# Performer linear attention, Gelu feed-forward and gated channel-mix block in fp32

A Trainium2 kernel in raw Bass, and a series of changes to it. Each change is traced through the code, then its result is given.

Three passes are printed, `keys_pass`, `attend_pass` and `feed_forward_pass`, and they exchange intermediates through internal DRAM tensors such as `xT_d`, `kv_d` and `z_d`. Each works on groups of 256 rows, and every engine walks a fixed job list (in the first two passes a shared `HEAD` and then a per-engine body whose entries carry a lead in groups). In `keys_pass` the Tensor engine transposes the normalised rows into the PSUM tensor `turn`, half a group at a time; Activation rounds each half into `xT.hi`, the Vector engine subtracts to get `xT.lo` and then raises `turn.free`. The Pool adds the two parts into `xT_whole`, which SP stores to `xT_d`. Within a pass, all ordering between engines is by hand-counted semaphores, and the helper `wait` drops any wait whose value is zero or less.

## The inputs

The reference program's inputs, by name, type and shape:

~~~text
L0_attn_x: float32 [8, 1024, 512]
L0_attn_wq: float32 [512, 16, 32]
L0_attn_wk: float32 [512, 16, 32]
L0_attn_wv: float32 [512, 16, 32]
L0_attn_wo: float32 [512, 512]
L0_attn_omega: float32 [128, 32]
L0_attn_ln1_g: float32 [512]
L0_attn_ln1_b: float32 [512]
L0_attn_w1: float32 [512, 2048]
L0_attn_b1: float32 [2048]
L0_attn_w2: float32 [2048, 512]
L0_attn_b2: float32 [512]
L0_attn_ln2_g: float32 [512]
L0_attn_ln2_b: float32 [512]
L0_ffn_W_r: float32 [512, 512]
L0_ffn_W_k: float32 [512, 512]
L0_ffn_W_v: float32 [512, 512]
L0_ffn_mu_r: float32 [512]
L0_ffn_mu_k: float32 [512]
~~~

## The kernel

This version passes the check below. Parts that the changes do not touch are left out, as marked.

~~~python
import concourse.bass as bass
from concourse import mybir
from contextlib import ExitStack
FP32 = mybir.dt.float32
FP32R = mybir.dt.float32r
ALU = mybir.AluOpType
ACT = mybir.ActivationFunctionType
AX = mybir.AxisListType
P = 128
D = 512
H = 16
KD = D // H
M = 128
FF = 2048
NC = D // P
HC = P // KD
FC = FF // P
TG = 2
GT = TG * P
W = D
USCALE = float(KD) ** -0.25
FLOOR = 1e-6 * float(M) ** 0.5
EPS0, EPS1 = 1e-5, 1e-6
TERMS = ((0, 0), (0, 1), (1, 0))
class Scope:
    def __init__(self, nc, name):
        self.nc, self.name, self.sems = nc, name, []
    def sbuf_tensor(self, name, shape, dt):
        return self.nc.sbuf_tensor(self.name + name, shape, dt)
    def psum_tensor(self, name, shape, dt):
        return self.nc.psum_tensor(self.name + name, shape, dt)
    def sem(self, name):
        self.sems.append(self.nc.alloc_semaphore(self.name + name))
        return self.sems[-1]
# ... lines 35 to 38 left out
class Bank:
    def __init__(self, mem, ctx, name):
        self.t = ctx.enter_context(mem.psum_tensor(name, [P, W], FP32))
        self.full = mem.sem(name + "_full")
        self.free = mem.sem(name + "_free")
class Pair:
    def __init__(self, mem, ctx, name, shape):
        self.hi = ctx.enter_context(mem.sbuf_tensor(name + "_hi", shape, FP32R))
        self.lo = ctx.enter_context(mem.sbuf_tensor(name + "_lo", shape, FP32R))
    def __getitem__(self, key):
        return (self.hi[key], self.lo[key])
def f32(ap):
    return ap.bitcast(FP32)
def wait(eng, sem, value):
    if isinstance(value, int) and value <= 0:
        return
    eng.wait_ge(sem, value)
def wait_alone(eng, sem, value, passed):
    wait(eng, sem, value)
    eng.sem_inc(passed, 1)
def product(pe, out, stationary, moving, start, stop):
# ... lines 60 to 62 left out
    return last
def halves(bank):
    return bank.t[:, :].rearrange("p (a n) -> p a n", a=2)
def by_head(bank):
    return bank[:, :].rearrange("p (h k) -> p h k", h=H)
def by_group(dram):
    return dram.rearrange("(g t p) d -> g p t d", t=TG, p=P)
def row_on_all(vector, n):
    return vector.rearrange("(a n) -> a n", a=1).broadcast_to([P, n])
# ... lines 72 to 76 left out
def split_weights(mem, ctx, name, weights, stages, banks=(), ident=None):
# ... lines 78 to 111 left out
    def hi(act, part=every):
        for n, src, dst, fill, _ in steps:
# ... lines 114 to 117 left out
            else:
                act.wait_ge(turned_full, fill + 1)
            act.activation(dst[0], src, ACT.Copy).then_inc(rounded, 1)
    def lo(dve, part=every):
        for k, (n, src, dst, _, _) in enumerate(steps):
            if n not in part:
# ... lines 124 to 127 left out
class Norm:
    def __init__(self, mem, ctx, name, eps):
        def sb(n, shape):
            return ctx.enter_context(mem.sbuf_tensor(f"{name}_{n}", shape, FP32))
# ... lines 132 to 145 left out
    def reduce(self, dve, g, tiles):
# ... lines 147 to 152 left out
        dve.wait_ge(c, g * n + 4)
        dve.tensor_scalar(self.base[:, :], self.mv[:, :, 1], self.eps, None, ALU.add).then_inc(c, 1)
        dve.tensor_scalar(self.negmean[:, :], self.mv[:, :, 0], -1.0, None, ALU.mult).then_inc(c, 1)
    def invert(self, pool, g):
        pool.wait_ge(self.chain, g * 6 + 6)
        pool.wait_ge(self.root, g + 1)
        pool.tensor_tensor(self.rstd[:, :], self.base[:, :], self.power[:, :], ALU.pow).then_inc(self.root, 1)
        pool.wait_ge(self.root, g + 2)
        pool.tensor_tensor(self.shift[:, :], self.negmean[:, :], self.rstd[:, :], ALU.mult).then_inc(self.ready, 1)
def after(n, count):
    return (n + 1) & (count - 1)
def keys_pass(nc, x, wq, wk, wv, omega, xn_d, xT_d, u_d, kv_d, z_d, n_batches, groups_per_batch):
    G = n_batches * groups_per_batch
    GB = groups_per_batch
# ... lines 167 to 169 left out
    with ctx:
        def sb(name, shape, dt=FP32):
            return ctx.enter_context(mem.sbuf_tensor(name, shape, dt))
# ... lines 173 to 221 left out
            for c in range(0, NC, TG):
                halves_of.append((view[:, c:c + TG, :], w[n][:, c:c + TG, :], False))
        load_w, _, hi_w, lo_w, w_split, _ = split_weights(mem, ctx, "w1", halves_of, stages)
        n_w = len(halves_of)
        def matrix(n):
            return range(n * n_w // 3, (n + 1) * n_w // 3)
        def rows(j):
            return slice(j * KD, (j + 1) * KD)
        PE_BODY = [("proj", 0, 0), ("k", 0, 1), ("k", 1, 1), ("q", 0, 1), ("proj", 1, 0), ("turn_k", 0, 1),
                   ("q", 1, 1), ("v", 0, 1), ("turn_k", 1, 1), ("kv", 0, 0), ("v", 1, 1), ("kv", 1, 0), ("kv", 2, 0),
                   ("turn_x", 0, 2), ("kv", 3, 0), ("turn_x", 1, 2)]
        DVE_BODY = [("top", 0, 0), ("sq", 0, 1), ("pk", 0, 0), ("top", 1, 0), ("pk", 1, 0), ("turn_k", 0, 1),
                    ("pk", 2, 0), ("pk", 3, 0), ("pk", 4, 0), ("stats", 0, 2), ("pk", 5, 0), ("kv", 0, 0),
                    ("turn_k", 1, 1), ("pk", 6, 0), ("kv", 1, 0), ("pk", 7, 0), ("sq", 1, 1), ("kv", 2, 0),
                    ("turn_x", 0, 2), ("v_out", 0, 1), ("kv", 3, 0), ("turn_x", 1, 2), ("v_out", 1, 1)]
        ACT_BODY = [("k", 0, 1), ("exp", 0, 0), ("exp", 1, 0), ("exp", 2, 0), ("exp", 3, 0), ("hi", 0, 0),
                    ("k", 1, 1), ("hi", 1, 0), ("q", 0, 1), ("hi", 2, 0), ("turn_k", 0, 1), ("hi", 3, 0),
                    ("exp", 4, 0), ("hi", 4, 0), ("exp", 5, 0), ("q", 1, 1), ("hi", 5, 0), ("exp", 6, 0),
                    ("turn_k", 1, 1), ("hi", 6, 0), ("exp", 7, 0), ("hi", 7, 0), ("norm", 0, 2), ("turn_x", 0, 2),
                    ("v_out", 0, 1), ("turn_x", 1, 2), ("v_out", 1, 1)]
        POOL_BODY = [("z", 0, 0), ("z", 1, 0), ("z", 2, 0), ("z", 3, 0), ("stats", 0, 2), ("z", 4, 0),
                     ("whole", 0, 1), ("z", 5, 0), ("z", 6, 0), ("z", 7, 0)]
        SP_BODY = [("x", 0, 2), ("whole", 0, 1), ("q", 1, 1), ("norm", 0, 2), ("sums", 0, 0)]
        HEAD = [("x", 0, 0), ("stats", 0, 0), ("norm", 0, 0), ("turn_x", 0, 0), ("turn_x", 1, 0), ("x", 0, 1),
                ("whole", 0, 0), ("weights", 0, 0), ("weights", 1, 0), ("k", 0, 0), ("weights", 2, 0), ("k", 1, 0),
                ("stats", 0, 1), ("sq", 0, 0), ("q", 0, 0), ("norm", 0, 1), ("sq", 1, 0), ("q", 1, 0),
                ("turn_k", 0, 0), ("turn_k", 1, 0), ("v", 0, 0), ("v_out", 0, 0), ("v", 1, 0), ("v_out", 1, 0),
                ("turn_x", 0, 1), ("turn_x", 1, 1)]
        def run(eng, do, order):
            def body(g, b, i):
                for job, n, lead in order:
                    if isinstance(g, int) and g + lead >= G:
                        continue
                    if job == "sums" and i != GB - 1:
                        continue
                    do(job, n, g + lead, b, (i + lead) % GB)
            for job, n, g in HEAD:
                do(job, n, g, 0, g)
            for b in range(n_batches):
                for i in range(GB):
                    body(b * GB + i, b, i)
        block = ctx.enter_context(nc.Block())
        @block.sync
        def _(sp):
            for j in range(HC):
                sp.dma_start(om4[:, j * KD:(j + 1) * KD], omega).then_inc(omega_loaded, 16)
            def do(job, n, g, b, i):
                if job == "x":
                    wait(sp, xn_ready, TG * g)
                    sp.dma_start(xin[:, :, :], x_g[g]).then_inc(x_loaded, 16)
                    if isinstance(g, int) and g == 0:
                        load_w(sp)
                if job == "norm":
                    sp.wait_ge(xn_ready, TG * g + TG)
                    sp.dma_start(xn_g[g], xn[:, :, :]).then_inc(xn_stored, 16)
                if job == "whole":
                    wait_alone(sp, xT_whole_ready, g + 1, sp_passed)
                    sp.dma_start(xT_d[g], xT_whole[:, :, :]).then_inc(xT_stored, 16)
                if job == "q" and n == 1:
                    for t in range(TG):
                        sp.wait_ge(dense[t].free, 3 * g + 2)
                    sp.dma_start(u_g[g], uq[:, :, :]).then_inc(u_stored, 16)
                if job == "sums":
                    wait_alone(sp, z_added[1], NC * g + NC, sp_passed)
                    wait_alone(sp, kv.free, NC * g + NC, sp_passed)
                    sp.dma_start(z_d[b], z_sum[:, :, :]).then_inc(sums_stored, 16)
                    own = kv_sum[:, :, :].rearrange("p n (q a m) -> p (n q) a m", q=2, a=2)
                    for a in range(2):
                        half = slice(a * 2 * KD, (a + 1) * 2 * KD)
                        sp.dma_start(kv_d[b][half, :, :], own[half, :, a, :]).then_inc(sums_stored, 16)
            run(sp, do, SP_BODY)
            sp.wait_ge(xn_stored, 16 * G)
            sp.wait_ge(xT_stored, 16 * G)
            sp.wait_ge(u_stored, 16 * G)
            sp.wait_ge(sums_stored, 48 * n_batches)
        @block.gpsimd
        def _(pool):
            make_identity(pool, ident, ident_made)
            norm.init(pool)
            def do(job, n, g, b, i):
                if job == "stats":
                    norm.invert(pool, g)
                if job == "whole":
                    pool.wait_ge(turn.free, 4 * g + 2)
                    wait(pool, xT_stored, 16 * g)
                    pool.tensor_tensor(xT_whole[:, :, :], f32(xT.hi[:, :, :]), f32(xT.lo[:, :, :]), ALU.add)\
                        .then_inc(xT_whole_ready, 1)
                if job == "z":
                    t, c = n // NC, n % NC
                    if i == 0 and t == 0:
                        if c == 0:
                            wait(pool, sums_stored, b * 48)
                        wait_alone(pool, e_ready[t], NC * g + c + 1, pool_passed)
                        pool.tensor_copy(z_sum[:, c, :], e[t][:, c, :]).then_inc(z_added[t], 1)
                    else:
                        wait(pool, z_added[1 - t], NC * (g + t - 1) + c + 1)
                        pool.wait_ge(e_ready[t], NC * g + c + 1)
                        pool.tensor_tensor(z_sum[:, c, :], z_sum[:, c, :], e[t][:, c, :], ALU.add)\
                            .then_inc(z_added[t], 1)
            run(pool, do, POOL_BODY)
        @block.scalar
        def _(act):
            act.wait_ge(omega_turned, 1)
            act.activation(omT.hi[:, :], kv.t[:, 0:M], ACT.Copy).then_inc(omega_rounded, 1)
            def do(job, n, g, b, i):
                if job == "weights":
                    hi_w(act, matrix(n))
                if job == "norm":
                    act.wait_ge(norm.ready, g + 1)
                    wait(act, turn.full, 4 * g - 2)
                    wait(act, xn_stored, 16 * g)
                    for t in range(TG):
                        act.activation(xn[:, t, :], xin[:, t, :], ACT.Identity, bias=norm.shift[:, t:t + 1],
                                       scale=norm.rstd[:, t:t + 1]).then_inc(xn_ready, 1)
                if job == "turn_x":
                    wait(act, xT_whole_ready, g)
                    act.wait_ge(turn.full, 4 * g + n + 1)
                    for t in range(TG):
                        wait(act, dense[t].full, 3 * g)
                    act.activation(xT.hi[:, 2 * n:2 * n + 2, :], halves(turn), ACT.Copy).then_inc(xT_hi, 1)
                if job == "q":
                    act.wait_ge(dense[n].full, 3 * g + 2)
                    wait(act, u_stored, 16 * g)
                    act.activation(uq[:, n, :], dense[n].t[:, :], ACT.Copy, scale=USCALE).then_inc(dense[n].free, 1)
                if job == "k":
                    act.wait_ge(dense[n].full, 3 * g + 1)
                    wait(act, turn.full, 4 * g)
                    wait(act, sq_ready[n], g)
                    act.activation(uk[:, n, :], dense[n].t[:, :], ACT.Copy, scale=USCALE)
                    act.activation(squares[n][:, :], dense[n].t[:, :], ACT.Square, scale=USCALE)\
                        .then_inc(dense[n].free, 1)
                if job == "v_out":
                    act.wait_ge(dense[n].full, 3 * g + 3)
                    wait(act, kv.full, NC * (g - 1))
                    act.activation(v_part[i % 2][:, n, :, 0, :], by_head(dense[n].t), ACT.Copy).then_inc(v_hi, 1)
                if job == "turn_k":
                    for j in range(HC):
                        wait(act, feat[j].full, TG * g)
                    act.wait_ge(turn.full, 4 * g + 3 + n)
                    act.activation(kT.hi[:, 2 * n:2 * n + 2, :], halves(turn), ACT.Copy).then_inc(kT_hi, 1)
                if job == "exp":
                    t, c = n // NC, n % NC
# ... lines 364 to 374 left out
                if job == "hi":
                    t, c = n // NC, n % NC
                    wait(act, kv.full, NC * (g - 1) + c + 1)
                    act.wait_ge(e_ready[t], NC * g + c + 1)
                    act.activation(pk[t].hi[:, c, :], e[t][:, c, :], ACT.Copy, bias=FLOOR).then_inc(pk_hi[t], 1)
            run(act, do, ACT_BODY)
        @block.vector
        def _(dve):
            dve.wait_ge(omega_rounded, 1)
            dve.tensor_tensor(omT.lo[:, :], kv.t[:, 0:M], f32(omT.hi[:, :]), ALU.subtract).then_inc(omega_ready, 1)
            def do(job, n, g, b, i):
                if job == "weights":
# ... lines 387 to 391 left out
                if job == "turn_x":
                    dve.wait_ge(xT_hi, 2 * g + n + 1)
                    dve.tensor_tensor(xT.lo[:, 2 * n:2 * n + 2, :], halves(turn),
                                      f32(xT.hi[:, 2 * n:2 * n + 2, :]), ALU.subtract).then_inc(turn.free, 1)
                if job == "v_out":
                    dve.wait_ge(v_hi, TG * g + n + 1)
# ... lines 398 to 403 left out
                if job == "sq":
                    dve.wait_ge(dense[n].free, 3 * g + 1)
                    wait(dve, below_ready, TG * (g - 1) + n + 1)
                    dve.tensor_reduce(sq[:, n, :], squares[n][:, :].rearrange("p (h k) -> p h k", h=H), AX.X,
                                      ALU.add).then_inc(sq_ready[n], 1)
                if job == "top":
                    t = TG * g + n
# ... lines 411 to 425 left out
                if job == "kv":
# ... lines 427 to 429 left out
                    wait(dve, kv.free, NC * (g - 1) + n + 1)
                    if i == 0:
                        dve.tensor_copy(kv_sum[:, n, :], kv.t[:, :]).then_inc(kv.free, 1)
                    else:
                        dve.tensor_tensor(kv_sum[:, n, :], kv.t[:, :], kv_sum[:, n, :], ALU.add).then_inc(kv.free, 1)
            run(dve, do, DVE_BODY)
        @block.tensor
        def _(pe):
            pe.wait_ge(omega_loaded, 16 * HC)
            pe.wait_ge(ident_made, 2)
            pe.transpose(kv.t[:, 0:P], om4[:, :], ident[:, :]).then_inc(omega_turned, 1)
            pe.wait_ge(omega_ready, 1)
            def do(job, n, g, b, i):
                if job in ("turn_x", "turn_k"):
                    src, fill = (xn, 4 * g + n) if job == "turn_x" else (uk, 4 * g + 2 + n)
                    if job == "turn_x":
                        pe.wait_ge(xn_ready, TG * g + TG)
                    else:
                        for t in range(TG):
                            pe.wait_ge(dense[t].free, 3 * g + 1)
                    wait(pe, turn.free, fill)
                    for c in range(2):
                        for t in range(TG):
                            last = pe.transpose(turn.t[:, c * GT + t * P:c * GT + (t + 1) * P],
                                                src[:, t, (2 * n + c) * P:(2 * n + c + 1) * P], ident[:, :])
                    last.then_inc(turn.full, 1)
                if job in ("q", "k", "v"):
                    k = "kqv".index(job)
                    if isinstance(g, int) and g == 0:
                        pe.wait_ge(w_split, (k + 1) * (n_w // 3))
                    pe.wait_ge(turn.free, 4 * g + 2)
                    wait(pe, dense[n].free, 3 * g + k)
                    for c in range(NC):
                        last = product(pe, dense[n].t[:, :], xT[:, c, n * P:(n + 1) * P], w[job][:, c, :],
                                       start=c == 0, stop=c == NC - 1)
                    last.then_inc(dense[n].full, 1)
                if job == "proj":
                    pe.wait_ge(turn.free, 4 * g + 4)
                    wait(pe, e_ready[1 - n], NC * g + NC if n == 1 else NC * g)
                    for c in range(NC):
                        for k, (x_, y_) in enumerate(TERMS):
                            for j in range(HC):
                                last = pe.matmul(feat[j].t[:, c * M:(c + 1) * M],
                                                 kT[rows(j), c, n * P:(n + 1) * P][x_], omT[rows(j), :][y_],
                                                 start=k == 0, stop=k == 2)
                                if c == NC - 1 and k == 2:
                                    last.then_inc(feat[j].full, 1)
                if job == "kv":
                    wait(pe, kv.free, NC * g + n)
                    for t in range(TG):
                        pe.wait_ge(dense[t].free, 3 * g + 3)
                        pe.wait_ge(pk_ready[t], NC * g + n + 1)
                    for q in range(2):
                        cols = slice(q * 2 * M, (q + 1) * 2 * M)
                        for t in range(TG):
                            for s in range(2):
                                last = pe.matmul(kv.t[:, cols], v[i % 2][:, t, (2 * n + q) * P:(2 * n + q + 1) * P],
                                                 pk[t][:, n, cols][s], start=t == 0 and s == 0,
                                                 stop=t == TG - 1 and s == 1)
                    last.then_inc(kv.full, 1)
            run(pe, do, PE_BODY)
    mem.end()
def attend_pass(nc, wo, omega, ln1_g, ln1_b, w_r, w_k, w_v, mu_r, mu_k, xn_d, xT_d, u_d, kv_d, z_d, y_d, r_d,
                den_d, rden_d, n_batches, groups_per_batch):
    G = n_batches * groups_per_batch
    GB = groups_per_batch
    S = GB * GT
# ... lines 497 to 499 left out
    with ctx:
        def sb(name, shape, dt=FP32):
            return ctx.enter_context(mem.sbuf_tensor(name, shape, dt))
# ... lines 503 to 540 left out
        turn = ctx.enter_context(mem.psum_tensor("turn", [P, W], FP32))
# ... lines 542 to 591 left out
        PE_BODY = [("max", 0, 0), ("z", 0, 0), ("num", 3, -1), ("k", 0, 0), ("max", 1, 0), ("z", 1, 0), ("k", 1, 0),
# ... lines 593 to 595 left out
        DVE_BODY = [("top", 0, 0), ("top", 1, 0), ("z", 1, 0), ("below", 0, 0), ("recip", 0, -1), ("mix", 0, 1),
# ... lines 597 to 599 left out
        ACT_BODY = [("num", 3, -1), ("norm", 0, -2), ("k", 0, 0), ("z", 1, 0), ("k", 1, 0), ("below", 0, 0),
# ... lines 601 to 603 left out
        POOL_BODY = [("diff", 0, 1), ("k", 0, 0), ("norm", 0, -2), ("k", 1, 0), ("mix", 0, 1), ("oT", 0, -1),
                     ("mix", 1, 1), ("stats", 0, -1)]
        SP_BODY = [("load_x", 0, 1), ("z", 0, 0), ("den_store", 0, -1), ("den_load", 0, -1), ("z", 1, 0),
                   ("rden_store", 0, -1), ("xb", 0, -1), ("rep_load", 0, -1), ("store_y", 0, -2), ("store_r", 0, 0),
                   ("kv", 0, 0), ("sq", 1, 1)]
        HEAD = [("load_x", 0), ("weights", 0), ("diff", 0), ("weights", 1), ("mix", 0), ("weights", 2), ("turn_q", 0),
                ("weights", 3), ("turn_q", 1), ("weights", 4), ("sq", 0), ("weights", 5), ("mix", 1), ("weights", 6),
                ("sq", 1), ("weights", 7)]
        OF_BATCH = ("z", "kv")
# ... lines 613 to 629 left out
        def _(sp):
# ... lines 631 to 634 left out
            sp.wait_ge(carried, 1)
            sp.dma_start(xT[:, :, 1:1 + GT], xT_d[0]).then_inc(x_loaded, 16)
            load_w(sp, range(2, 3))
            sp.dma_start(z_in[:, :, :], z_d[0][:, 0:2, :]).then_inc(z_loaded, 16)
# ... lines 639 to 644 left out
            def do(job, n, g, b, i):
                if job == "sq" and n == 1:
                    sp.wait_ge(q_turned, 2 * g + 2)
                    wait_alone(sp, squared, TG * g + TG, sp_passed)
                    sp.dma_start(uq[:, :, :], u_g[after(g, G)]).then_inc(q_loaded, 16)
                if job == "load_x" and not (isinstance(g, int) and g == 0):
                    wait_alone(sp, carried, g + 1, sp_passed)
                    sp.dma_start(xT[:, :, 1:1 + GT], xT_d[g]).then_inc(x_loaded, 16)
                if job == "z" and n == 0:
                    wait_alone(sp, z_turned, 2 * b + 1, sp_passed)
                    sp.dma_start(z_in[:, :, :], z_d[b][:, 2:4, :]).then_inc(z_loaded, 16)
                if job == "z" and n == 1:
                    wait_alone(sp, z_turned, 2 * b + 2, sp_passed)
                    sp.dma_start(kv_in, kv_d[b]).then_inc(kv_loaded, 16)
                if job == "kv":
                    wait_alone(sp, kv_turned, b + 1, sp_passed)
                    sp.dma_start(z_in[:, :, :], z_d[after(b, n_batches)][:, 0:2, :]).then_inc(z_loaded, 16)
                if job == "den_store":
                    wait_alone(sp, num.free, NC * g + NC, sp_passed)
                    for pp in range(2):
                        row = pair_of(2 * pp)[1]
                        sp.dma_start(den_d[g][pp], raw[row:row + 2, :, pp * GT:(pp + 1) * GT]).then_inc(den_stored, 16)
                if job == "den_load":
                    wait_alone(sp, den_stored, 32 * g + 32, sp_passed)
                    wait(sp, rden_ready, g)
                    sp.dma_start(den[:, :], den_d[g].rearrange("s a c (q n) -> (s a c q) n", n=2 * KD // 2))\
                        .then_inc(den_loaded, 16)
                if job == "rden_store":
                    wait_alone(sp, rden_ready, g + 1, sp_passed)
                    sp.dma_start(rden_d[g].rearrange("s a c (q n) -> (s a c q) n", n=2 * KD // 2), rden[:, :])\
                        .then_inc(rden_stored, 16)
                if job == "rep_load":
                    wait_alone(sp, rden_stored, 16 * g + 16, sp_passed)
                    wait(sp, oT_ready, g)
                    for j in range(HC):
# ... lines 680 to 682 left out
                if job == "xb":
# ... lines 684 to 686 left out
                    if not (isinstance(g, int) and g == 0):
                        wait_alone(sp, wo_free[1], g, sp_passed)
                    sp.dma_start(xb[:, :, :], xn_g[g]).then_inc(xb_loaded, 16)
                if job == "store_r":
# ... lines 691 to 702 left out
        def _(pool):
# ... lines 704 to 709 left out
            pool.tensor_tensor(fold[:, :].rearrange("p (a k) -> p a k", a=2), parts[:, :, 0, :], parts[:, :, 1, :],
                               ALU.add).then_inc(ones_made, 1)
            for k, at in enumerate(j * (KD + 1) + s * H for j in range(HC) for s in range(2)):
                pool.wait_ge(mask_made, k + 1)
                pool.tensor_tensor(mask[:, :], mask[:, :], ident[:, at:at + HC * (NC - 1) + 1:HC], ALU.add)\
                    .then_inc(mask_made, 1)
            pool.memset(f32(kvz.hi[:, :, :, :]), 0.0).then_inc(kvz_cleared, 1)
            pool.memset(f32(kvz.lo[:, :, :, :]), 0.0).then_inc(kvz_cleared, 1)
            def do(job, n, g, b, i):
                if job == "diff":
                    pool.wait_ge(x_loaded, 16 * g + 16)
                    pool.wait_ge(carried, g + 1)
                    wait(pool, mix_full, 2 * g)
                    pool.tensor_tensor(diff[:, :, :], xT[:, :, 1:1 + GT], xT[:, :, 0:GT], ALU.subtract)\
                        .then_inc(diff_ready, 1)
                if job == "mix":
                    pool.wait_ge(mix_hi, 2 * g + n + 1)
                    pool.tensor_tensor(mix[n].lo[:, :, :], mixed[:, :, :], f32(mix[n].hi[:, :, :]), ALU.subtract)\
                        .then_inc(mix_ready, 1)
                if job == "k":
                    pool.wait_ge(ka_hi, 2 * g + n + 1)
                    pool.tensor_tensor(ka.lo[:, 2 * n:2 * n + 2, :], act_k2[n][:, :, :],
                                       f32(ka.hi[:, 2 * n:2 * n + 2, :]), ALU.subtract).then_inc(ka_ready, 1)
                if job == "oT":
                    pool.wait_ge(oT_hi, g + 1)
                    pool.tensor_tensor(oT.lo[:, :, :], o[:, :, :], f32(oT.hi[:, :, :]), ALU.subtract)\
                        .then_inc(oT_ready, 1)
                if job == "stats":
                    norm.invert(pool, g)
                if job == "norm":
                    if isinstance(g, int) and g == 0:
                        pool.wait_ge(consts_loaded, 16 * 4)
                    for t in range(TG):
                        pool.wait_ge(y_ready, TG * g + t + 1)
                        pool.tensor_tensor(y[:, t, :], y[:, t, :], gain[:, :], ALU.mult).then_inc(gained, 1)
                        pool.wait_ge(gained, TG * g + t + 1)
                        pool.tensor_tensor(y[:, t, :], y[:, t, :], offset[:, :], ALU.add).then_inc(offsets, 1)
            run(pool, do, POOL_BODY)
        @block.scalar
        def _(act):
            act.wait_ge(omega_turned, 1)
            act.activation(omT.hi[:, :], num.t[:, 0:M], ACT.Copy).then_inc(omega_rounded, 1)
            def exps(cc, j, g):
                act.wait_ge(feat[j].full, 4 * g + 3 + cc)
                act.activation(feat[j].t[:, :], feat[j].t[:, :], ACT.Exp).then_inc(e_ready[j], 1)
            def round_up(cc, j, g):
                act.wait_ge(e_ready[j], 2 * g + cc + 1)
                wait(act, num.full, NC * g + 2 * cc)
                act.activation(pT[j].hi[:, :], feat[j].t[:, :], ACT.Copy, bias=FLOOR).then_inc(pT_hi[j], 1)
            def do(job, n, g, b, i):
                if job == "weights":
# ... lines 761 to 767 left out
                if job == "turn_q":
                    act.wait_ge(q_turned, 2 * g + n + 1)
                    for j in range(HC):
                        wait(act, feat[j].full, 4 * g - 1 + n)
                    act.activation(qT.hi[:, 2 * n:2 * n + 2, :], turn_halves, ACT.Copy).then_inc(qT_hi, 1)
                if job == "below":
                    act.wait_ge(below_turned, g + 1)
                    for j in range(HC):
                        wait(act, feat[j].full, 4 * g)
                    act.activation(belowT[:, :], turn[:, 0:GT], ACT.Copy).then_inc(belowT_ready, 1)
                if job == "exp":
                    exps(n, 0, g)
# ... lines 780 to 787 left out
                if job == "num":
                    act.wait_ge(num.full, NC * g + n + 1)
                    wait(act, o_ready, 2 * g)
                    wait(act, den_stored, 32 * g)
                    act.activation(raw[:, n, :], num.t[:, :], ACT.Copy).then_inc(num.free, 1)
                if job == "oT":
                    act.wait_ge(o_ready, 2 * g + 2)
                    for t in range(TG):
                        wait(act, wo_full[t], g)
                    act.activation(oT.hi[:, :, :], o[:, :, :], ACT.Copy).then_inc(oT_hi, 1)
                if job == "mix":
                    act.wait_ge(mix_full, 2 * g + n + 1)
                    for t in range(TG):
                        wait(act, (k_full, r_full)[n][t], g)
                    act.activation(mix[n].hi[:, :, :], mixed[:, :, :], ACT.Copy).then_inc(mix_hi, 1)
                if job == "r":
                    act.wait_ge(r_full[n], g + 1)
# ... lines 805 to 808 left out
                if job == "k":
                    act.wait_ge(k_full[n], g + 1)
                    wait(act, ka_ready, 2 * g + n - 1)
                    act.activation(act_k2[n][:, :, :], halves(gated[n]), ACT.Relu).then_inc(k_free[n], 1)
                    act.wait_ge(k_free[n], g + 1)
                    act.activation(act_k2[n][:, :, :], act_k2[n][:, :, :], ACT.Square).then_inc(act_k2_ready, 1)
                    for t in range(TG):
                        wait(act, out_full[t], g)
                    act.wait_ge(act_k2_ready, 2 * g + n + 1)
                    act.activation(ka.hi[:, 2 * n:2 * n + 2, :], act_k2[n][:, :, :], ACT.Copy).then_inc(ka_hi, 1)
                if job == "norm":
                    act.wait_ge(norm.ready, g + 1)
# ... lines 821 to 832 left out
                if job == "kv":
                    act.wait_ge(kv_turned, b + 1)
                    own = turn[:, :].rearrange("p (c j k) -> p c j k", c=NC, j=HC)
                    for j in range(HC):
                        at = pair_of(j)[0]
                        act.activation(kvz.hi[:, :, j, at:at + KD], own[:, :, j, :], ACT.Copy).then_inc(kvz_hi, 1)
            run(act, do, ACT_BODY)
        @block.vector
        def _(dve):
            dve.memset(xT[:, :, 0:1], 0.0).then_inc(carried, 1)
            dve.wait_ge(omega_rounded, 1)
            dve.tensor_tensor(omT.lo[:, :], num.t[:, 0:M], f32(omT.hi[:, :]), ALU.subtract).then_inc(omega_ready, 1)
            dve.wait_ge(mask_made, 2 * HC + 1)
            dve.tensor_copy(pick[:, :, :], mask[:, :].unsqueeze(2).broadcast_to([P, NC, M])).then_inc(pick_ready, 1)
            def do(job, n, g, b, i):
                if job == "weights":
                    lo_w(dve, (n,))
                if job == "sq":
                    dve.wait_ge(squared, TG * g + n + 1)
                    dve.tensor_reduce(sq[:, n, :, :], squares[:, :].rearrange("p (c h k) -> p c h k", c=NC, h=HC), AX.X,
                                      ALU.add).then_inc(sq_ready, 1)
                if job == "turn_q":
                    dve.wait_ge(qT_hi, 2 * g + n + 1)
                    dve.tensor_tensor(qT.lo[:, 2 * n:2 * n + 2, :], turn_halves, f32(qT.hi[:, 2 * n:2 * n + 2, :]),
                                      ALU.subtract).then_inc(q_split, 1)
                if job == "mix":
# ... lines 859 to 867 left out
                    if n == 1 and i == GB - 1:
                        dve.wait_ge(mix_full, 2 * g + 2)
                        dve.memset(xT[:, :, 0:1], 0.0).then_inc(carried, 1)
                    elif n == 1:
                        dve.wait_ge(mix_full, 2 * g + 2)
                        dve.tensor_copy(xT[:, :, 0:1], xT[:, :, GT:GT + 1]).then_inc(carried, 1)
                if job == "top":
                    for j in range(HC):
# ... lines 876 to 907 left out
                if job == "out":
                    dve.wait_ge(out_full[n], g + 1)
                    dve.scalar_tensor_tensor(out=gate[:, n, :], in0=gate[:, n, :], scalar=1.0, in1=gated[n].t[:, :],
                                             op0=ALU.add, op1=ALU.mult).then_inc(out_free[n], 1)
                if job == "wo":
                    dve.wait_ge(wo_full[n], g + 1)
# ... lines 914 to 942 left out
        def _(pe):
# ... lines 944 to 949 left out
            def do(job, n, g, b, i):
# ... lines 951 to 1016 left out
                if job == "wo":
                    pe.wait_ge(oT_ready, g + 1)
                    pe.wait_ge(out_free[n], min(g + 2, G) if isinstance(g, int) else g + 2)
                    for c in range(NC):
                        last = product(pe, gated[n].t[:, :], oT[:, c, n * P:(n + 1) * P], w["o"][:, c, :],
# ... lines 1022 to 1068 left out
def feed_forward_pass(nc, x, w1, b1, w2, b2, ln2_g, ln2_b, y_d, r_d, out, n_groups):
    G = n_groups
    x_g, y_g, r_g, out_g = by_group(x), by_group(y_d), by_group(r_d), by_group(out)
    NH = FC // 2
    HB = 4
    mem = Scope(nc, "ffn_")
    ctx = ExitStack()
    with ctx:
        def sb(name, shape, dt=FP32):
            return ctx.enter_context(mem.sbuf_tensor(name, shape, dt))
# ... lines 1079 to 1120 left out
        BODY = ([("w1", 0, 0), ("w1", 1, 0), ("w1", 2, 0), ("base", 0, 0)]
# ... lines 1122 to 1142 left out
        def _(sp):
            sp.dma_start(y[:, :, :], y_g[0]).then_inc(y_loaded, 16)
            def do(job, n, g):
                if job == "weights":
                    for k in (2 * n, 2 * n + 1):
                        wait(sp, w_split, k - ns + 1)
                        sp.dma_start(stage(k), pieces[k][0]).then_inc(loaded[k % ns], 16)
                    if n == 0:
                        for dst, src in ((bias2[:, :], row_on_all(b2, D)), (gain[:, :], row_on_all(ln2_g, D)),
                                         (offset[:, :], row_on_all(ln2_b, D)),
                                         (bias1[:, :], b1.rearrange("(c p) -> p c", p=P))):
                            with nc.allow_non_contiguous_dma(reason="one vector of the layer's width"):
                                sp.dma_start(dst, src).then_inc(consts_loaded, 16)
                if job == "base":
                    for m in range(2):
                        sp.wait_ge(turn[m].full, g + 1)
                    wait_alone(sp, yb_ready, g + 1, sp_passed)
                    sp.dma_start(y[:, :, :], y_g[after(g, G)]).then_inc(y_loaded, 16)
                    wait_alone(sp, base_ready, g, sp_passed)
                    wait(sp, stored, 16 * g)
                    if isinstance(g, int) and g == 0:
                        sp.wait_ge(w_split, len(pieces))
                    sp.dma_start(x_in[:, :, :], x_g[g]).then_inc(xr_loaded, 16)
                    sp.dma_start(r_in[:, :, :], r_g[g]).then_inc(xr_loaded, 16)
                if job == "end":
                    sp.wait_ge(done, g + 1)
                    sp.dma_start(out_g[g], x_in[:, :, :]).then_inc(stored, 16)
# ... lines 1170 to 1173 left out
        def _(pool):
# ... lines 1175 to 1177 left out
            def do(job, n, g):
                if job == "base":
                    pool.wait_ge(y_loaded, 16 * g + 16)
                    wait(pool, sum_ready, TG * g)
                    pool.tensor_tensor(yb[:, :, :], y[:, :, :], bias2[:, :].unsqueeze(1).broadcast_to([P, TG, D]),
                                       ALU.add).then_inc(yb_ready, 1)
                if job == "end":
                    norm.invert(pool, g)
                    pool.wait_ge(normed, TG * g + TG)
                    pool.tensor_tensor(s[:, :, :], s[:, :, :], gain[:, :].unsqueeze(1).broadcast_to([P, TG, D]),
                                       ALU.mult).then_inc(gained, 1)
                    pool.wait_ge(gained, g + 1)
                    pool.tensor_tensor(s[:, :, :], s[:, :, :], offset[:, :].unsqueeze(1).broadcast_to([P, TG, D]),
                                       ALU.add).then_inc(offsets, 1)
                    pool.wait_ge(offsets, g + 1)
                    pool.wait_ge(base_ready, g + 1)
                    pool.tensor_tensor(x_in[:, :, :], s[:, :, :], x_in[:, :, :], ALU.add).then_inc(done, 1)
            run(pool, do)
        @block.scalar
        def _(act):
            def do(job, n, g):
                if job == "weights":
                    for k in (2 * n, 2 * n + 1):
                        act.wait_ge(loaded[k % ns], 16 * (k // ns + 1))
                        act.activation(pieces[k][1][0], stage(k), ACT.Copy).then_inc(rounded, 1)
                if job == "turn":
                    for m in range(HB):
                        wait(act, hidden[m].full, (NH // HB) * g)
                    for m in range(2):
                        act.wait_ge(turn[m].full, g + 1)
                        act.activation(yT.hi[:, 2 * m:2 * m + 2, :], halves(turn[m]), ACT.Copy).then_inc(yT_hi, 1)
                if job == "w1":
                    bank = hidden[n % HB]
                    if n == 0 and isinstance(g, int) and g == 0:
                        act.wait_ge(consts_loaded, 16 * 4)
                    act.wait_ge(bank.full, (NH // HB) * g + n // HB + 1)
                    prev = n - 2 if n >= 2 else n - 2 + NH
                    wait(act, h_ready[prev % HB], (NH // HB) * g + (prev // HB + 1 if n >= 2 else 0))
                    for a in range(2):
                        last = act.activation(hid[n % 2][:, a, :], bank.t[:, a * GT:(a + 1) * GT], ACT.Gelu,
                                              bias=bias1[:, 2 * n + a:2 * n + a + 1])
                    last.then_inc(bank.free, 1)
                    act.wait_ge(bank.free, (NH // HB) * g + n // HB + 1)
                    if n < HB:
                        for t in range(TG):
                            wait(act, result[t].full, g)
                    else:
                        act.wait_ge(used[n % HB], (NH // HB - 1) * g + n // HB)
                    act.activation(hT[n % HB].hi[:, :, :], hid[n % 2][:, :, :], ACT.Copy).then_inc(h_hi[n % 2], 1)
                if job == "end":
                    act.wait_ge(norm.ready, g + 1)
                    for t in range(TG):
                        act.activation(s[:, t, :], s[:, t, :], ACT.Identity, bias=norm.shift[:, t:t + 1],
                                       scale=norm.rstd[:, t:t + 1]).then_inc(normed, 1)
# ... lines 1232 to 1234 left out
            def do(job, n, g):
                if job == "weights":
                    for k in (2 * n, 2 * n + 1):
                        dve.wait_ge(rounded, k + 1)
                        dve.tensor_tensor(pieces[k][1][1], stage(k), f32(pieces[k][1][0]), ALU.subtract)\
                            .then_inc(w_split, 1)
                if job == "turn":
                    for m in range(2):
                        dve.wait_ge(yT_hi, 2 * g + m + 1)
                        dve.tensor_tensor(yT.lo[:, 2 * m:2 * m + 2, :], halves(turn[m]),
                                          f32(yT.hi[:, 2 * m:2 * m + 2, :]), ALU.subtract).then_inc(turn[m].free, 1)
                if job == "w1":
                    dve.wait_ge(h_hi[n % 2], (NH // 2) * g + n // 2 + 1)
                    dve.tensor_tensor(hT[n % HB].lo[:, :, :], hid[n % 2][:, :, :], f32(hT[n % HB].hi[:, :, :]),
                                      ALU.subtract).then_inc(h_ready[n % HB], 1)
                if job == "base":
                    dve.wait_ge(xr_loaded, 32 * g + 32)
                    dve.scalar_tensor_tensor(out=x_in[:, :, :], in0=r_in[:, :, :], scalar=0.5, in1=x_in[:, :, :],
                                             op0=ALU.mult, op1=ALU.add).then_inc(base_ready, 1)
                if job == "end":
                    for t in range(TG):
                        dve.wait_ge(result[t].full, g + 1)
                        dve.wait_ge(yb_ready, g + 1)
                        wait(dve, done, g)
                        dve.tensor_tensor(s[:, t, :], result[t].t[:, :], yb[:, t, :], ALU.add).then_inc(sum_ready, 1)
                    dve.wait_ge(sum_ready, TG * g + TG)
                    wait(dve, norm.ready, g)
                    norm.reduce(dve, g, [s[:, t, :] for t in range(TG)])
# ... lines 1263 to 1306 left out
def performer_and_gated_block(nc, x, wq, wk, wv, wo, omega, ln1_g, ln1_b, w1, b1, w2, b2, ln2_g, ln2_b,
                              w_r, w_k, w_v, mu_r, mu_k, out):
    B, S, _ = x.shape
# ... lines 1310 to 1313 left out
    xn_d = nc.dram_tensor("xn_d", rows, FP32, kind="Internal").ap()
    xT_d = nc.dram_tensor("xT_d", [n_groups, P, NC, GT], FP32, kind="Internal").ap()
    u_d = nc.dram_tensor("u_d", rows, FP32, kind="Internal").ap()
    y_d = nc.dram_tensor("y_d", rows, FP32, kind="Internal").ap()
    r_d = nc.dram_tensor("r_d", rows, FP32, kind="Internal").ap()
    kv_d = nc.dram_tensor("kv_d", [B, P, H // 2, M], FP32, kind="Internal").ap()
    z_d = nc.dram_tensor("z_d", [B, P, NC, HC * M], FP32, kind="Internal").ap()
    keys_pass(nc, x_rows, wq, wk, wv, omega, xn_d, xT_d, u_d, kv_d, z_d, B, S // GT)
    den_d = nc.dram_tensor("den_d", [n_groups, 2, 2, NC, GT], FP32, kind="Internal").ap()
    rden_d = nc.dram_tensor("rden_d", [n_groups, 2, 2, NC, GT], FP32, kind="Internal").ap()
# ... lines 1324 to 1326 left out
_INS = ['L0_attn_x', 'L0_attn_wq', 'L0_attn_wk', 'L0_attn_wv', 'L0_attn_wo', 'L0_attn_omega', 'L0_attn_ln1_g',
        'L0_attn_ln1_b', 'L0_attn_w1', 'L0_attn_b1', 'L0_attn_w2', 'L0_attn_b2', 'L0_attn_ln2_g', 'L0_attn_ln2_b',
        'L0_ffn_W_r', 'L0_ffn_W_k', 'L0_ffn_W_v', 'L0_ffn_mu_r', 'L0_ffn_mu_k']
_OUTS = [((8, 1024, 512), 'float32')]
def kernel(**inputs):
# ... lines 1332 to 1337 left out
    for name in _INS:
        a = _np.ascontiguousarray(inputs[name])
        arrays[f"in_{name}_dram"] = a
        args.append(nc.dram_tensor(f"in_{name}_dram", a.shape, _mybir.dt.from_np(a.dtype), kind="ExternalInput").ap())
    for i, (shape, dtype) in enumerate(_OUTS):
        dt = _mybir.dt.from_np(_np.dtype(dtype))
        args.append(nc.dram_tensor(f"out_{i}_dram", shape, dt, kind="ExternalOutput").ap())
# ... lines 1345 to 1349 left out
~~~

## The check

Each version is built for the chip and then run in the instruction-level simulator with its race detector on. The run must end, and the outputs must be finite and agree with the reference within bounds. A version can fail by a data race (a PSUM bank conflict among them), a semaphore race, a deadlock, NaN or inf, wrong values, a read of memory that it has not written, or a refusal by the build. The simulator fills memory that was never written with NaN and refuses most reads of bytes that still belong to an earlier tile.

## Change 1, to the kernel above

~~~diff
--- before.py
+++ after.py
@@ -240,7 +240,7 @@
                     ("turn_k", 1, 1), ("hi", 6, 0), ("exp", 7, 0), ("hi", 7, 0), ("norm", 0, 2), ("turn_x", 0, 2),
                     ("v_out", 0, 1), ("turn_x", 1, 2), ("v_out", 1, 1)]
         POOL_BODY = [("z", 0, 0), ("z", 1, 0), ("z", 2, 0), ("z", 3, 0), ("stats", 0, 2), ("z", 4, 0),
-                     ("whole", 0, 1), ("z", 5, 0), ("z", 6, 0), ("z", 7, 0)]
+                     ("z", 5, 0), ("z", 6, 0), ("z", 7, 0)]
         SP_BODY = [("x", 0, 2), ("whole", 0, 1), ("q", 1, 1), ("norm", 0, 2), ("sums", 0, 0)]
         HEAD = [("x", 0, 0), ("stats", 0, 0), ("norm", 0, 0), ("turn_x", 0, 0), ("turn_x", 1, 0), ("x", 0, 1),
                 ("whole", 0, 0), ("weights", 0, 0), ("weights", 1, 0), ("k", 0, 0), ("weights", 2, 0), ("k", 1, 0),
@@ -275,7 +275,7 @@
                     sp.wait_ge(xn_ready, TG * g + TG)
                     sp.dma_start(xn_g[g], xn[:, :, :]).then_inc(xn_stored, 16)
                 if job == "whole":
-                    wait_alone(sp, xT_whole_ready, g + 1, sp_passed)
+                    wait_alone(sp, xT_whole_ready, 2 * g + 2, sp_passed)
                     sp.dma_start(xT_d[g], xT_whole[:, :, :]).then_inc(xT_stored, 16)
                 if job == "q" and n == 1:
                     for t in range(TG):
@@ -301,11 +301,6 @@
             def do(job, n, g, b, i):
                 if job == "stats":
                     norm.invert(pool, g)
-                if job == "whole":
-                    pool.wait_ge(turn.free, 4 * g + 2)
-                    wait(pool, xT_stored, 16 * g)
-                    pool.tensor_tensor(xT_whole[:, :, :], f32(xT.hi[:, :, :]), f32(xT.lo[:, :, :]), ALU.add)\
-                        .then_inc(xT_whole_ready, 1)
                 if job == "z":
                     t, c = n // NC, n % NC
                     if i == 0 and t == 0:
@@ -334,10 +329,11 @@
                         act.activation(xn[:, t, :], xin[:, t, :], ACT.Identity, bias=norm.shift[:, t:t + 1],
                                        scale=norm.rstd[:, t:t + 1]).then_inc(xn_ready, 1)
                 if job == "turn_x":
-                    wait(act, xT_whole_ready, g)
                     act.wait_ge(turn.full, 4 * g + n + 1)
                     for t in range(TG):
                         wait(act, dense[t].full, 3 * g)
+                    wait(act, xT_stored, 16 * g)
+                    act.activation(xT_whole[:, 2 * n:2 * n + 2, :], halves(turn), ACT.Copy).then_inc(xT_whole_ready, 1)
                     act.activation(xT.hi[:, 2 * n:2 * n + 2, :], halves(turn), ACT.Copy).then_inc(xT_hi, 1)
                 if job == "q":
                     act.wait_ge(dense[n].full, 3 * g + 2)
~~~

The change drops the Pool's `whole` job and has the Activation engine fill `xT_whole` from `turn` in two halves, with SP waiting for `2 * g + 2`. Two things are to be checked: whether `turn.free` orders the next `pe.transpose` into `turn` after the `xT_whole` copy's read, and whether `xT_stored` keeps each half of `xT_whole` from being overwritten before its store ends.

The fill of half `n` has number `4 * g + n`, and the next fill waits for `turn.free` at `4 * g + n + 1`. That count includes the Vector subtract of the half, which waits for `xT_hi` at `2 * g + n + 1`. The increment sits on the `xT.hi` copy, and the `xT_whole` copy stands in front of it in a queue that the Trainium skill's PSUM page calls strict FIFO. Both Activation reads of `turn` are over before the Vector read starts and before the next transpose.

`xT_whole_ready` has one producer left, with two increments per group. SP's store waits for `2 * g + 2`, which is 2, then 4, so both halves are written. A copy of group `g` waits for `xT_stored` at `16 * g`, the full 16 of every earlier store, and store `g` cannot be issued before those copies, so counts of two stores never mix. Store `g - 1` needs the `2 * g` copies of earlier groups, all ahead in Activation's queue, so that wait closes no circle. The removed `wait(act, xT_whole_ready, g)` guarded the Pool's read of `xT.hi`, which is gone; `HEAD` still lists `whole`, but the Pool's `do` issues nothing for it.

Verdict: it passes the check.

Result: the version passed the check.

## Change 2, on top of change 1

~~~diff
--- before.py
+++ after.py
@@ -444,6 +444,10 @@
                         for t in range(TG):
                             pe.wait_ge(dense[t].free, 3 * g + 1)
                     wait(pe, turn.free, fill)
+                    if job == "turn_x":
+                        wait(pe, xT_whole_ready, 2 * g if n == 0 else 2 * g + 1)
+                    elif n == 0:
+                        pe.wait_ge(xT_whole_ready, 2 * g + 2)
                     for c in range(2):
                         for t in range(TG):
                             last = pe.transpose(turn.t[:, c * GT + t * P:c * GT + (t + 1) * P],
~~~

The change adds waits on `xT_whole_ready` in the Tensor engine before both `turn_x` fills of `turn` and before the first `turn_k` fill. Two things are to be checked: whether each awaited count is reachable from work issued before that fill, and whether the counts cover every `xT_whole` copy that reads the contents of `turn` about to be replaced.

Activation raises `xT_whole_ready` twice per group, once per half, and places that copy before the `xT.hi` copy in its strict FIFO queue. For group 0 the first wait is 0 and is dropped. The second fill needs 1, produced by half 0 once `turn.full` is 1; the first `turn_k` fill needs 2, produced by half 1 once `turn.full` is 2. In general the awaited copies need fills already issued, `dense[t].full` at `3 * g` from `v` products that precede those fills, and `xT_stored` at `16 * g`, whose stores wait for at most `2 * g` copies. None of these needs the fill being held, and `wait(pe, turn.free, fill)` in front already implies each count.

Fill `4 * g + 1` replaces half 0 of group `g`, read by copy number `2 * g + 1`, and that is its count. Fill `4 * g + 2` replaces half 1, read by copy `2 * g + 2`, again its count. After group 0, fill `4 * g` replaces `turn_k` data, and its count `2 * g` covers all copies of earlier groups. The second `turn_k` fill also replaces `turn_k` data, which no `xT_whole` copy reads.

Verdict: it passes the check.

Result: the version passed the check.

## Change 3, on top of change 2

~~~diff
--- before.py
+++ after.py
@@ -329,12 +329,13 @@
                         act.activation(xn[:, t, :], xin[:, t, :], ACT.Identity, bias=norm.shift[:, t:t + 1],
                                        scale=norm.rstd[:, t:t + 1]).then_inc(xn_ready, 1)
                 if job == "turn_x":
+                    wait(act, xT_whole_ready, g)
                     act.wait_ge(turn.full, 4 * g + n + 1)
                     for t in range(TG):
                         wait(act, dense[t].full, 3 * g)
+                    act.activation(xT.hi[:, 2 * n:2 * n + 2, :], halves(turn), ACT.Copy).then_inc(xT_hi, 1)
                     wait(act, xT_stored, 16 * g)
                     act.activation(xT_whole[:, 2 * n:2 * n + 2, :], halves(turn), ACT.Copy).then_inc(xT_whole_ready, 1)
-                    act.activation(xT.hi[:, 2 * n:2 * n + 2, :], halves(turn), ACT.Copy).then_inc(xT_hi, 1)
                 if job == "q":
                     act.wait_ge(dense[n].full, 3 * g + 2)
                     wait(act, u_stored, 16 * g)
~~~

The change moves the `xT_whole` copy and its `xT_stored` wait after the `xT.hi` copy in `turn_x`, and adds an Activation wait for `xT_whole_ready` at `g`. Two things are to be checked: whether every refill of `turn` is held until the `xT_whole` copy has read it, and whether the `xT_stored` and `xT_whole_ready` waits can always be met in the engines' job orders.

The second `turn_x` fill waits for `xT_whole_ready` at `2 * g + 1` and the first `turn_k` fill at `2 * g + 2`. Only Activation's `xT_whole` copies raise that semaphore, twice per group, so each refill by the Tensor engine follows the copy that read the old half.

`xT_stored` at `16 * g` needs store `g - 1`, which needs `2 * g` copies, all of them ahead in Activation's queue; the wait for `g` needs no more. Both can be met.

What decides is the Vector engine's `turn_x`, which waits only on `dve.wait_ge(xT_hi, 2 * g + n + 1)` and then reads `halves(turn)`. `xT_hi` is now raised before the `xT_whole` copy, which reads the same `halves(turn)`. In group 0, half 0, the Vector wait is for 1, and Activation's store wait of 0 is dropped, so both engines go on to `turn` together. Its 512 fp32 columns are 2048 bytes, one bank, on all partitions. The Trainium skill's PSUM page counts two engines reading one bank and quadrant at once as a collision that corrupts data, and no semaphore separates them.

Verdict: it fails with a data race.

Result: the version failed with a data race.

~~~text
PsumBankConflict: PSUM bank conflict (core 0): DVE READ(keys_turn) and the earlier Activation READ(keys_turn) both use PSUM bank 2, partitions 0-31, and nothing orders them: the earlier instruction is Activation instruction #5 and engine DVE is only synchronized with Activation instructions through #4. Two engines may not access one 2048-byte PSUM bank within the same 32-partition quadrant at the same time, reads included and whether or not their bytes overlap (here partitions 0-127 on Activation and 0-127 on DVE): the bank is one single-ported RAM per partition and the hardware does not arbitrate. On trn2 the NEFF runs to completion and NRT reports TRAINIUM_NC_ERROR_TYPE_PSUM_COLLISION (NRT_EXEC_COMPLETED_WITH_ERR, code 1004), a colliding read can return corrupted data and a colliding Activation or DVE write is mostly dropped; measured for every pairing of a PE write, an Activation read or write and a DVE read or write in one block, clean across quadrants and across banks. Order the two with a semaphore wait, or put them on different banks. (neuron-cc's scheduler fences such pairs, in a pass concourse does not run; Tile serializes the accesses to each PSUM bank.)
[cut]
~~~
